# A change to a kernel

A Trainium2 kernel in raw Bass. Each change is traced through the code before it is run; then its result is given, and at the end why.

## The inputs

From the reference program:

~~~python
kernel_name = 'mk_gnn_ffn_d1_gnn_r8_95a2b8'
~~~

The reference program's inputs, by name, type and shape:

~~~text
x: float32 [12500, 256]
src: int32 [200000]
dst: int32 [200000]
edge_weight: float32 [200000]
L0_gnn_eps: float32 [1]
L0_gnn_W1: float32 [256, 256]
L0_gnn_b1: float32 [256]
L0_gnn_g1: float32 [256]
L0_gnn_be1: float32 [256]
L0_gnn_W2: float32 [256, 256]
L0_gnn_b2: float32 [256]
L0_gnn_g2: float32 [256]
L0_gnn_be2: float32 [256]
L0_ffn_W1: float32 [256, 1024]
L0_ffn_b1: float32 [1024]
L0_ffn_Wg: float32 [1024, 8]
L0_ffn_bg: float32 [8]
L0_ffn_Wd: float32 [8, 1024, 256]
L0_ffn_bd: float32 [8, 256]
~~~

## The kernel

This version passes the check below. Parts that the changes do not touch are left out, as marked.

~~~python
from contextlib import ExitStack
import concourse.bass as bass
from concourse import mybir
F32 = mybir.dt.float32
F32R = mybir.dt.float32r
F16 = mybir.dt.float16
BF16 = mybir.dt.bfloat16
I32 = mybir.dt.int32
ALU = mybir.AluOpType
ACT = mybir.ActivationFunctionType
AX = mybir.AxisListType
P = 128
N = 12500
E = 200000
D = 256
DH = D // P
HID = 1024
KC = HID // P
NE = 8
EPS = 1e-5
CH = 4
# ... lines 22 to 24 left out
LAST = NCH - 1
GT = 14
# ... lines 27 to 31 left out
NB = NBK + 1
# ... lines 33 to 35 left out
QJ = QS * RUN
VALS = 5
SORTED = VALS * QJ
BATCH = 28
# ... lines 40 to 50 left out
CX = 4
# ... lines 52 to 54 left out
CAP = -(-(N + 2 * (P - 1)) // 8) * 8
PAIRS_E = NE // 2
NOWHERE = PAIRS_E * CAP
STRAY = NOWHERE + P
REGION_ROWS = STRAY + CN
PAY_X = HID
PAY_GATE = HID + D
PAY_TOKEN = PAY_GATE + NE
PAY = PAY_TOKEN + 4
NO_TOKEN = 1 << 20
TTILES = N // P + NE
# ... lines 66 to 72 left out
        self.eng, self.sem = eng, sem
# ... lines 74 to 77 left out
    def link(self, ins):
        self.n += 1
        ins.then_inc(self.sem, 1)
        self.eng.wait_ge(self.sem, self.n)
# ... lines 82 to 85 left out
    def sb(self, name, shape, dt=F32):
        return self.ctx.enter_context(self.nc.sbuf_tensor(f"{self.phase}_{name}", shape, dt))
    def ps(self, name, shape, dt=F32):
        return self.ctx.enter_context(self.nc.psum_tensor(f"{self.phase}_{name}", shape, dt))
    def sem(self, name):
        return self.ctx.enter_context(self.nc.semaphore(f"{self.phase}_{name}"))
def later(i, by):
    return not isinstance(i, int) or i >= by
class Constants:
    def __init__(self, m):
        self.ident = m.sb("ident", [P, P])
        self.after = m.sb("after", [P, P], BF16)
# ... lines 98 to 103 left out
        self.steps = m.sem("steps")
        self.pe_turn = m.sem("pe_turn")
        self.act_turn = m.sem("act_turn")
        self.dve_turn = m.sem("dve_turn")
# ... lines 108 to 121 left out
        self.only = m.sb("only", [P, BATCH - 1 + P], BF16)
# ... lines 123 to 126 left out
        self.row = m.sb("row", [P, NG, GT, 2], BF16)
# ... lines 128 to 134 left out
def sort_edges(nc, c, k, x, src, dst, weight, gnn_eps, plain):
    with ExitStack() as ctx:
# ... lines 137 to 158 left out
        only = m.sb("only", [P, BATCH - 1 + P], I32)
        equal = m.sb("equal", [P, P])
        tiles = m.sb("tiles", [BATCH, T2, NB, 2])
        pairs = m.sb("pairs", [BATCH, T2, NB])
        upto = m.sb("upto", [BATCH, T2 + 1, NB])
        offset = m.sb("offset", [P, T2, NB, 2], F16)
        need_i = m.sb("need_i", [BATCH, NB], I32)
        need = m.sb("need", [BATCH, NB])
        base = m.sb("base", [BATCH, NB])
# ... lines 168 to 187 left out
        wide = counts.rearrange("p b f -> p (b f)").rearrange("p (g c) -> p g c", c=16)
# ... lines 189 to 200 left out
        iotas = m.sem("iotas")
# ... lines 202 to 228 left out
        act_turn = c.act_turn
        dve_turn = c.dve_turn
# ... lines 231 to 235 left out
        with nc.Block() as block:
# ... lines 237 to 277 left out
            def _(pool):
                pool.iota(ramp[:], [[1, P]], base=0, channel_multiplier=-1).then_inc(iotas, 1)
                pool.iota(line[:], [[1, P]], base=0, channel_multiplier=0).then_inc(iotas, 1)
                pool.iota(down[:], [[0, 1]], base=0, channel_multiplier=1).then_inc(iotas, 1)
                pool.iota(rev[:], [[-1, NE]], base=NE, channel_multiplier=0).then_inc(iotas, 1)
                pool.iota(of_bucket[:], [[1, NB], [0, 2]], base=0, channel_multiplier=0).then_inc(iotas, 1)
                pool.iota(of_run[:], [[1, RUNS]], base=0, channel_multiplier=0).then_inc(iotas, 1)
                pool.iota(run[:], [[P, QS]], base=0, channel_multiplier=1).then_inc(iotas, 1)
                pool.iota(only[:], [[1, BATCH - 1 + P]], base=1 - BATCH, channel_multiplier=0).then_inc(iotas, 1)
                pool.wait_ge(iotas, 8)
# ... lines 288 to 290 left out
                pool.iota(spread, [[1, BATCH], [0, P]], base=0, channel_multiplier=-1).then_inc(iotas, 1)
            @block.scalar
            def _(act):
                def keep_column(a):
                    act.wait_ge(col_done, a + 1)
                    for b in range(4):
                        tiles = min(4, GT - 4 * b)
# ... lines 298 to 305 left out
                def totals_of(i, s, before):
                    if later(i, 2):
                        act.wait_ge(stored[s], 16 * before)
                        act.sem_inc(act_turn, 1)
# ... lines 310 to 313 left out
                def turn(i, s, before):
# ... lines 315 to 320 left out
                    act.activation(std[:, s], squares[:, s], ACT.Sqrt, scale=1.0 / D, bias=eps[:, 0:1]).then_inc(std_ready, 1)
                    act.wait_ge(norm_ready, i + 1)
                    for j in range(CH):
                        ins = act.activation(xn[:, s, j, :], xt[:, s, j, :], ACT.Identity,
                                             scale=rstd[:, s, j, 0:1], bias=lift[:, s, j, 0:1])
# ... lines 326 to 343 left out
            def _(dve):
                steps = Steps(dve, steps_sem)
                dve.wait_ge(iotas, 8)
                dve.tensor_scalar(c.ident[:], ramp[:], 0.0, None, ALU.is_equal)
                dve.tensor_scalar(k.ident16[:], ramp[:], 0.0, None, ALU.is_equal).then_inc(consts, 1)
# ... lines 349 to 390 left out
                dve.wait_ge(iotas, 9)
# ... lines 392 to 394 left out
                def means(i, s):
# ... lines 396 to 400 left out
                    dve.tensor_scalar(mean[:, s], total_x[:, s], -1.0 / D, None, ALU.mult).then_inc(mean_ready, 1)
                def scales(i, s):
# ... lines 403 to 406 left out
                    dve.tensor_tensor(lift[:, s], mean[:, s], rstd[:, s], ALU.mult).then_inc(norm_ready, 1)
                def buckets(n):
                    if n >= BATCH:
                        dve.wait_ge(ranked, 2 * (n - BATCH + 1))
                    dve.tensor_tensor(hot[:, n % BATCH], k.bucket_pairs(n).unsqueeze(2).to_broadcast([P, T2, NB, 2]),
                                      k.of_bucket[:].unsqueeze(1).to_broadcast([P, T2, NB, 2]),
                                      ALU.is_equal).then_inc(hot_ready, 1)
# ... lines 414 to 418 left out
                def offsets(b):
# ... lines 420 to 436 left out
                    dve.tensor_tensor(offset[0:BATCH, :, :, 1], pairs[:], tiles[:, :, :, 0], ALU.add).then_inc(offset_ready, 1)
                def highest(n):
                    for h, (a0, a1) in enumerate(HALVES):
                        dve.wait_ge(ranked, 2 * n + h + 1)
                        dve.tensor_reduce(place[:, n % BATCH, 2 * a0:2 * a1].rearrange("p (a u) -> p a u", u=2),
                                          ranks[:, a0:a1, 0:2 * NB].rearrange("p a (b u) -> p a u b", u=2)[:, :, :, 0:NBK],
                                          AX.X, ALU.max).then_inc(reduced, 1)
# ... lines 444 to 455 left out
                def totals():
# ... lines 457 to 460 left out
                    dve.sem_inc(dve_turn, 1)
                    dve.tensor_copy(runsT[:], ranks[0:NG, 2, 0:NB]).then_inc(asked, 1)
                    dve.wait_ge(answered, 2)
                    dve.sem_inc(dve_turn, 1)
# ... lines 465 to 468 left out
                    dve.sem_inc(dve_turn, 1)
# ... lines 470 to 473 left out
                    dve.sem_inc(dve_turn, 1)
# ... lines 475 to 485 left out
                    dve.sem_inc(dve_turn, 1)
# ... lines 487 to 503 left out
                dve.sem_inc(dve_turn, 1)
# ... lines 505 to 589 left out
def send_messages(nc, c, k, plain, messages):
    SLOTS = 4
    with ExitStack() as ctx:
# ... lines 593 to 619 left out
        window_in = [m.sem(f"window_in{s}") for s in range(SLOTS)]
# ... lines 621 to 625 left out
        sent = [m.sem(f"sent{s}") for s in range(SLOTS)]
# ... lines 627 to 631 left out
        act_turn = c.act_turn
        dve_turn = c.dve_turn
# ... lines 634 to 646 left out
        with nc.Block() as block:
            @block.sync
            def _(sp):
                def group(i, s, turn):
                    base = sp.value_load(k.bases[0:1, ds(i, 1)], min_val=0, max_val=N - 1)
                    if later(i, SLOTS):
                        sp.wait_ge(rest_ready, i - SLOTS + 1)
                    sp.dma_start(window[:, s, :], plain[ds(base, P), :]).then_inc(window_in[s], 16)
                sp.wait_ge(zero_set, 1)
                end = sp.value_load(c.starts[0:1, NBK:NB], min_val=0, max_val=MAXRUNS * RUN)
                sp.dma_start(messages[ds(end, CROWS), :].rearrange("(p j) f -> p j f", p=P),
                             zeros[:].unsqueeze(1).to_broadcast([P, CJ, ROW])).then_inc(zero_out, 16)
# ... lines 659 to 661 left out
            def _(pool):
# ... lines 663 to 666 left out
                pool.wait_ge(pads_set, SLOTS)
                def group(i, s, turn):
                    pool.wait_ge(meta_ready, i + 1)
                    for q in range(QS):
# ... lines 671 to 676 left out
                        ).then_inc(sent[s], 16)
                all_groups(pool, group)
                for s in range(SLOTS):
                    pool.wait_ge(sent[s], 16 * QS * TURNS)
            @block.vector
            def _(dve):
# ... lines 683 to 685 left out
                def rows_of(i, d):
                    if later(i, 2):
                        dve.wait_ge(sorted_, i - 1)
                    wide = [P, GT, P // 2, 2]
                    dve.tensor_tensor(pairs(in_row[:, d]), k.row[:, ds(i, 1), :, :].rearrange("p o t u -> p (o t) u").unsqueeze(2).to_broadcast(wide),
                                      k.of_row[:].rearrange("p (m u) -> p m u", u=2).unsqueeze(1).to_broadcast(wide),
                                      ALU.is_equal).then_inc(in_row_ready, 1)
                def slots_of(i, d):
                    once = [P, GT, QJ // 2, 2]
                    wide = [P, GT, VALS, QJ // 2, 2]
# ... lines 696 to 702 left out
                    dve.tensor_tensor(
                        of_slot[:, d].rearrange("p t v (j u) -> p t v j u", u=2), pairs(in_slot[:]).unsqueeze(2).to_broadcast(wide),
                        k.vals[:, ds(i, 1), :, :, :].rearrange("p o t v u -> p (o t) v u").unsqueeze(3).to_broadcast(wide),
                        ALU.mult).then_inc(of_slot_ready, 1)
                def picks(i, q):
# ... lines 708 to 710 left out
                    dve.sem_inc(dve_turn, 1)
                    dve.tensor_scalar(pick[:, q * RUN:(q + 1) * RUN, :], ps_local[:, q % 2], k.down[:, 0:1], None,
                                      ALU.is_equal).then_inc(pick_ready, 1)
                def meta(i, s, d, turn):
                    dve.wait_ge(found_ready, i + 1)
                    if later(i, SLOTS):
                        dve.wait_ge(sent[s], 16 * QS * turn)
                    dve.sem_inc(dve_turn, 1)
# ... lines 719 to 822 left out
            def _(act):
                def keep(i, s, turn, q):
                    if q == 0 and later(i, SLOTS):
                        act.wait_ge(sent[s], 16 * QS * turn)
                    act.wait_ge(gathered, QS * i + q + 1)
                    act.activation(msg[:, s, q, :, 0:D], ps_msg[:, q % 2, :, :], ACT.Copy).then_inc(kept, 1)
                def take(i, d):
# ... lines 830 to 833 left out
                    act.activation(local[:, d, :], ps_found[:, 0:QJ], ACT.Copy).then_inc(local_ready, 1)
                    act.activation(found[:, d], ps_found[:, 0:SORTED].rearrange("p (v q) -> p v q", q=QJ), ACT.Copy).then_inc(found_ready, 1)
                def take_turned(i, d):
# ... lines 837 to 839 left out
                    act.activation(localT[0:QJ, d, :], ps_turned[0:QJ, 0:P], ACT.Copy).then_inc(localT_ready, 1)
                def high(i, s, turn):
# ... lines 842 to 844 left out
                    act.sem_inc(act_turn, 1)
                    act.activation(parts[:, s % 2, 0, :], window[:, s, :], ACT.Copy).then_inc(high_ready, 1)
# ... lines 847 to 864 left out
def collect(nc, c, src, dst, weight, plain, messages, hid):
    with ExitStack() as ctx:
# ... lines 867 to 902 left out
        act_turn = c.act_turn
        dve_turn = c.dve_turn
# ... lines 905 to 938 left out
        with nc.Block() as block:
# ... lines 940 to 968 left out
            def _(pool):
                general = pool.value_load(c.flag[0:1, 0:1], min_val=0, max_val=1)
                def slow_bucket(b, u, i):
                    def chunk(e, final):
                        pool.wait_ge(chunk_in, 64 if final else 48)
                        pool.sem_clear(chunk_in)
                        for t in range(GT):
                            pool.indirect_dma_start(
                                out=gathered[:, t, :], out_offset=None, in_=plain[:, :],
                                in_offset=bass.IndirectOffsetOnAxis(ap=dst_col[:, t:t + 1], axis=0),
# ... lines 979 to 987 left out
            def _(dve):
# ... lines 989 to 992 left out
                def finish(b, s, uses):
# ... lines 994 to 999 left out
                    dve.sem_inc(dve_turn, 1)
                    own_sum(dve, s, ps_sum[:, s, 0:D]).then_inc(sums_ready, 1)
                def bucket(b, u, i):
# ... lines 1003 to 1007 left out
                    for h, (j0, j1) in enumerate(HALVES):
# ... lines 1009 to 1011 left out
                        dve.sem_inc(dve_turn, 1)
                        if h == 0:
                            wide = [P, CX, P]
# ... lines 1015 to 1020 left out
                        if h == 0:
                            dve.wait_ge(high_ready, b + 1)
                            dve.sem_inc(dve_turn, 1)
# ... lines 1024 to 1106 left out
            def _(act):
                general = act.value_load(c.flag[0:1, 0:1], min_val=0, max_val=1)
                def bucket(b, u, i):
# ... lines 1110 to 1113 left out
                    act.sem_inc(act_turn, 1)
# ... lines 1115 to 1119 left out
                def keep(b, i, u):
                    act.wait_ge(turned, b + 1)
                    act.sem_inc(act_turn, 1)
                    act.activation(place(i, u), turned_sums(u % 2), ACT.Copy).then_inc(kept, 1)
                def slow_bucket(b, u, i):
                    act.wait_ge(bucket_turned, 1)
                    act.sem_clear(bucket_turned)
                    act.activation(place(i, u), turned_sums(0), ACT.Copy).then_inc(bucket_kept, 1)
# ... lines 1128 to 1132 left out
def linear(nc, c, w1, b1, g1, be1, w2, b2, g2, be2, hid, scale, shift):
    with ExitStack() as ctx:
        m = Memory(nc, ctx, "lin")
        hT = m.sb("hT", [P, 2, DH, CN])
        w_sb = m.sb("w_sb", [P, 2, DH, D])
# ... lines 1138 to 1152 left out
        act_turn = c.act_turn
        dve_turn = c.dve_turn
# ... lines 1155 to 1158 left out
        with nc.Block() as block:
            @block.sync
            def _(sp):
                for a, (w, vs) in enumerate(((w1, (b1, g1, be1)), (w2, (b2, g2, be2)))):
                    sp.dma_start(w_sb[:, a, :, :], w.rearrange("(k p) o -> p k o", p=P)).then_inc(params_in, 16)
# ... lines 1164 to 1167 left out
            def _(dve):
                steps = Steps(dve, steps_sem)
                def records(i, base):
                    dve.wait_ge(hid_ready, DH * (base + i + 1))
                    dve.sem_inc(dve_turn, 1)
# ... lines 1173 to 1176 left out
                def affine(a, sc, sh, base):
                    steps.restart()
                    records(LAST - 1, base)
                    steps.link(records(LAST, base))
# ... lines 1181 to 1186 left out
                    steps.link(dve.tensor_tensor(sc[:], tmp[:], vec[:, a, 1, :], ALU.mult))
                    steps.link(dve.tensor_tensor(tmp[:], mv[:, :, 0], sc[:], ALU.mult))
# ... lines 1189 to 1191 left out
                for a, (sc, sh) in enumerate(((sc1, sh1), (scale, shift))):
# ... lines 1193 to 1196 left out
            def _(pe):
                pe.wait_ge(params_in, 16 * 2 * (1 + 3 * DH))
                def layer1(i, s):
# ... lines 1200 to 1202 left out
                    for o in range(DH):
                        for h in range(DH):
                            ins = pe.matmul(ps_h[:, s, o, :], w_sb[:, 0, h, o * P:(o + 1) * P], columns(i, h),
                                            start=(h == 0), stop=(h == DH - 1))
                        ins.then_inc(hid_done, 1)
                def layer2(i, s):
                    pe.wait_ge(hT_ready, i + 1)
                    pe.wait_ge(hid_ready, DH * (NCH + i - 1))
                    for o in range(DH):
                        for h in range(DH):
                            ins = pe.matmul(ps_h[:, s, o, :], w_sb[:, 1, h, o * P:(o + 1) * P], hT[:, s, h, :],
# ... lines 1214 to 1226 left out
            def _(act):
                act.wait_ge(params_in, 16 * 2 * (1 + 3 * DH))
                def keep_first(i, s):
                    act.wait_ge(hid_done, DH * (i + 1))
                    act.sem_inc(act_turn, 1)
# ... lines 1232 to 1234 left out
                def keep_second(i, s):
                    for o in range(DH):
                        act.wait_ge(hid_done, DH * (NCH + i) + o + 1)
                        act.sem_inc(act_turn, 1)
                        act.activation(columns(i, o), ps_h[:, s, o, :], ACT.Identity,
                                       bias=vec[:, 1, 0, o:o + 1]).then_inc(hid_ready, 1)
                def norm(i, s):
                    act.wait_ge(hid_done, DH * (NCH + i - 1))
                    act.sem_inc(act_turn, 1)
                    for h in range(DH):
                        ins = act.activation(hT[:, s, h, :], columns(i, h), ACT.Relu,
                                             scale=sc1[:, h:h + 1], bias=sh1[:, h:h + 1])
# ... lines 1247 to 1257 left out
                with act.Fori(0, LAST // 2, 1) as i:
                    norm(2 * i + 1, 0)
                    keep_second(2 * i, 1)
                    norm(2 * i + 2, 1)
                    keep_second(2 * i + 1, 0)
# ... lines 1263 to 1269 stand in the diff
        w_hi = m.sb("w_hi", [P, DH, HID], F32R)
        w_lo = m.sb("w_lo", [P, DH, HID], F32R)
        wg_parts = m.sb("wg_parts", [P, KC, 2 * NE], F32R)
        xnT_hi = m.sb("xnT_hi", [P, 2, DH, CN], F32R)
# ... lines 1274 to 1285 left out
        pay = m.sb("pay", [P, 2, CH, PAY])
        w_in_pay = pay[:, 0].rearrange("p c f -> p (c f)")[:, 0:DH * HID].rearrange("p (k o) -> p k o", k=DH)
# ... lines 1288 to 1298 left out
        token = m.sb("token", [P, CH])
        token_i = m.sb("token_i", [P, CH], I32)
# ... lines 1301 to 1303 left out
        first_i = m.sb("first_i", [P, NE], I32)
        sign_i = m.sb("sign_i", [P, NE], I32)
        sign = m.sb("sign", [P, NE])
        place = m.sb("place", [P, CH, NE])
        where = m.sb("where", [P, CH])
        where_i = m.sb("where_i", [P, 2, CH], I32)
# ... lines 1310 to 1317 left out
        iotas = m.sem("iotas")
# ... lines 1319 to 1335 left out
        back_done = m.sem("back_done")
        back_ready = m.sem("back_ready")
        logit_done = m.sem("logit_done")
        chosen_ready = m.sem("chosen_ready")
# ... lines 1340 to 1346 stand in the diff
        steps_sem = c.steps
        PARAMS = 3 + KC
        def all_chunks(eng, chunk):
            chunk(0, 0, 0)
# ... lines 1351 to 1357 left out
        def later(i, by=1):
            return not isinstance(i, int) or i >= by
# ... lines 1360 to 1363 left out
        with nc.Block() as block:
            @block.sync
            def _(sp):
# ... lines 1367 to 1376 left out
                sp.dma_start(w_in_pay, w1.rearrange("(k p) o -> p k o", p=P)).then_inc(params_in, 16)
                sp.dma_start(wg_sb[:], wg.rearrange("(k p) o -> p k o", p=P)).then_inc(params_in, 16)
                sp.dma_start(bg_sb[:], bg.partition_broadcast(P)).then_inc(params_in, 16)
                for k in range(KC):
                    sp.dma_start(b_sb[:, k:k + 1], b1[k * P:(k + 1) * P].rearrange("(p o) -> p o", o=1)).then_inc(params_in, 16)
# ... lines 1382 to 1385 left out
                with sp.Fori(0, NE, 1) as e:
# ... lines 1387 to 1389 left out
                    sp.dma_start(expert_w[:, ds(e, 1), :, :].rearrange("p o k f -> p (o k) f"),
                                 wd.rearrange("e (k p) f -> p (e k) f", p=P)[:, ds(e * KC, KC), :]).then_inc(w_in, 16)
# ... lines 1392 to 1394 left out
            def _(pool):
                pool.iota(token_i[:], [[P, CH]], base=0, channel_multiplier=1).then_inc(iotas, 1)
                pool.iota(first_i[:], [[CAP, PAIRS_E], [CAP - 1, 2]], base=0, channel_multiplier=0).then_inc(iotas, 1)
                pool.iota(sign_i[:], [[0, PAIRS_E], [-2, 2]], base=1, channel_multiplier=0).then_inc(iotas, 1)
                def send(i, s):
                    pool.wait_ge(where_ready, i + 1)
                    pool.wait_ge(x2_copied, i + 1)
                    pool.wait_ge(back_ready, KC * (i + 1))
                    pool.sem_inc(pool_turn, 1)
                    for j in range(CH):
                        pool.indirect_dma_start(
                            out=regions[:, :],
                            out_offset=bass.IndirectOffsetOnAxis(ap=where_i[:, s, j:j + 1], axis=0),
                            in_=pay[:, s, j, :], in_offset=None,
                        ).then_inc(sent[s], 16)
                def chunk(i, s, before):
                    if later(i):
                        send(i - 1, 1 - s)
                    if later(i, 2):
                        pool.wait_ge(sent[s], 16 * CH * before)
                    pool.wait_ge(residual_ready, i + 1)
# ... lines 1416 to 1424 stand in the diff
                def second_output(i, k):
                    if k == 0 and later(i):
                        act.wait_ge(xn_turned, i)
                        act.sem_inc(act_turn, 1)
                    ins = act.activation(out2[:, k, :], hid[:, ds(i, 1), k, :].rearrange("p o n -> p (o n)"), ACT.Relu,
                                         scale=scale[:, k:k + 1], bias=shift[:, k:k + 1])
                    if k == DH - 1:
                        ins.then_inc(out2_ready, 1)
                def keep_xnT(i, s):
                    act.wait_ge(xn_turned, i + 1)
                    act.activation(xnT_hi[:, s], ps_x[:].rearrange("p c f -> p (c f)").rearrange("p (k n) -> p k n", k=DH),
                                   ACT.Copy).then_inc(xnT_hi_ready, 1)
                def keep_back(i, s, k, before):
                    if k == 0 and later(i, 2):
                        act.wait_ge(sent[s], 16 * CH * before)
                    act.wait_ge(back_done, KC * i + k + 1)
                    act.sem_inc(act_turn, 1)
                    act.activation(pay[:, s, :, k * P:(k + 1) * P], ps_b[:, k % 2, :, :], ACT.Copy).then_inc(back_ready, 1)
                def keep_logits(i):
                    act.wait_ge(logit_sum, i + 1)
                    if later(i):
                        act.wait_ge(logit_done, i)
                        act.sem_inc(act_turn, 1)
                    act.activation(gT[:], ps_g[0:2 * NE, :], ACT.Copy).then_inc(logit_kept, 1)
                def chunk(i, s, before):
                    for k in range(KC):
                        act.wait_ge(h_done, KC * i + k + 1)
                        act.sem_inc(act_turn, 1)
# ... lines 1453 to 1473 left out
            def _(dve):
# ... lines 1475 to 1478 left out
                steps.link(dve.tensor_copy(w_hi[:], w_in_pay))
                steps.link(dve.tensor_copy(wg_hi, wg_sb[:]))
                steps.link(dve.tensor_tensor(w_lo[:], w_in_pay, w_hi[:].bitcast(F32), ALU.subtract))
                steps.link(dve.tensor_tensor(wg_lo, wg_sb[:], wg_hi.bitcast(F32), ALU.subtract))
                dve.sem_inc(split, 1)
                dve.memset(pay[:, :, :, PAY_TOKEN:PAY], 0.0)
                dve.wait_ge(iotas, 3)
                steps.link(dve.tensor_copy(sign[:], sign_i[:]))
                steps.link(dve.tensor_copy(token[:], token_i[:]))
                steps.link(dve.tensor_scalar(stray[:], token[:], float(STRAY), None, ALU.add))
                steps.link(dve.tensor_copy(first[:], first_i[:]))
                wide = [P, CH, NE]
# ... lines 1491 to 1507 left out
                def guess():
                    steps.link(dve.tensor_scalar(v, mv[:, :, 1], EPS, None, ALU.add))
                    steps.link(dve.tensor_scalar(r.bitcast(I32), v.bitcast(I32), 1, None, ALU.arith_shift_right))
                    steps.link(dve.tensor_scalar(r.bitcast(I32), r.bitcast(I32), -1.0, ROOT_GUESS, ALU.mult, ALU.add))
                def closer():
                    steps.link(dve.scalar_tensor_tensor(half[:], r, -0.5, r, ALU.mult, ALU.mult))
# ... lines 1514 to 1522 left out
                def keep_xnT_rest(i, s):
                    dve.wait_ge(xnT_hi_ready, i + 1)
                    dve.sem_inc(dve_turn, 1)
                    dve.tensor_tensor(xnT_lo[:, s], ps_x[:].rearrange("p c f -> p (c f)").rearrange("p (k n) -> p k n", k=DH),
                                      xnT_hi[:, s].bitcast(F32), ALU.subtract).then_inc(xnT_ready, 1)
                def keep_rest(i, k):
                    dve.wait_ge(act_hi_ready, KC * i + k + 1)
                    dve.sem_inc(dve_turn, 1)
                    dve.tensor_tensor(act_lo[:, k % 2, :], act_h[:, k % 2, :], act_hi[:, k % 2, :].bitcast(F32),
                                      ALU.subtract).then_inc(act_lo_ready, 1)
                def choose(i, s):
# ... lines 1534 to 1546 left out
                    dve.tensor_tensor(chosen16[:], chosen[:], sign[:].unsqueeze(1).to_broadcast(wide), ALU.mult).then_inc(chosen_ready, 1)
# ... lines 1548 to 1599 left out
            def _(pe):
# ... lines 1601 to 1652 left out
                def chunk(i, s, before):
                    for k in range(KC):
# ... lines 1655 to 1658 left out
                        for q in range(DH):
# ... lines 1660 to 1663 left out
                            for w, a in ((w_hi, xnT_hi), (w_hi, xnT_lo), (w_lo, xnT_hi)):
                                ins = pe.matmul(ps_h[:, k % 2, :], w[:, q, k * P:(k + 1) * P], a[:, s, q, :],
                                                start=(q == 0 and w is w_hi and a is xnT_hi),
# ... lines 1667 to 1682 left out
                turn_back(0)
                turn_xn(0)
                all_chunks(pe, chunk)
                back(LAST, KC - 1)
                add_logits(LAST, KC - 2)
# ... lines 1688 to 1694 stand in the diff
        w_lo = m.sb("w_lo", [P, NE, KC, D], F32R)
        b_sb = m.sb("b_sb", [P, NE, D])
        w_hi = m.sb("w_hi", [P, NE, KC, D], F32R)
# ... lines 1698 to 1708 stand in the diff
        cum = m.sb("cum", [P, NE])
        sign_i = m.sb("sign_i", [P, NE], I32)
        sign = m.sb("sign", [P, NE])
        offset = m.sb("offset", [P, NE])
# ... lines 1713 to 1723 stand in the diff
        iotas = m.sem("iotas")
        none_set = m.sem("none_set")
        none_out = m.sem("none_out")
        table_ready = m.sem("table_ready")
        pay_in = [m.sem(f"pay_in{s}") for s in range(SLOTS)]
        turned = m.sem("turned")
        w_hi_ready = m.sem("w_hi_ready")
        part_ready = m.sem("part_ready")
        w_split = m.sem("w_split")
        hT_hi_ready = m.sem("hT_hi_ready")
        hT_ready = m.sem("hT_ready")
        total_ready = m.sem("total_ready")
        y_done = m.sem("y_done")
        res_ready = m.sem("res_ready")
        out_done = [m.sem(f"out_done{s}") for s in range(2)]
        pool_turn = c.pool_turn
        dve_turn = c.dve_turn
        sp_turn = c.sp_turn
        steps_sem = c.steps
        U = SLOTS
        FULL = TTILES // U
        def half_of(w, n):
            return w[:, n // 2, ds(n % 2 * (KC // 2), KC // 2), :].rearrange("p k f -> p (k f)")
        def part(n):
            return hT_hi[:, n % 2].rearrange("p k q -> p (k q)")
        def all_tiles(eng, tile):
            for u in range(U):
                tile(u, u, 0)
            with eng.Fori(1, FULL, 1) as i:
                for u in range(U):
                    tile(U * i + u, u, i)
            for u in range(TTILES - U * FULL):
                tile(U * FULL + u, u, FULL)
        def later(i, by):
            return not isinstance(i, int) or i >= by
        with nc.Block() as block:
            @block.sync
            def _(sp):
                sp.wait_ge(none_set, 1)
                for e in range(NE):
                    end = sp.value_load(ends[0:1, e:e + 1], min_val=0, max_val=NOWHERE - P)
                    sp.dma_start(regions[ds(end, P), :], none[:]).then_inc(none_out, 16)
                sp.dma_start(regions[NOWHERE:NOWHERE + P, :], none[:]).then_inc(none_out, 16)
# ... lines 1767 to 1772 stand in the diff
                        sp.sem_inc(sp_turn, 1)
                    at = sp.value_load(row_i[0:1, ds(i, 1)], min_val=0, max_val=NOWHERE)
                    sp.dma_start(pay[:, u % SLOTS, :], regions[ds(at, P), :]).then_inc(pay_in[u % SLOTS], 16)
                all_tiles(sp, tile)
# ... lines 1777 to 1784 stand in the diff
                    pool.indirect_dma_start(
                        out=out[:, :], out_offset=bass.IndirectOffsetOnAxis(ap=token[:, u % 2, :], axis=0),
                        in_=res[:, u % 2, :], in_offset=None, bounds_check=N - 1, oob_is_err=False,
                    ).then_inc(out_done[u % 2], 16)
                all_tiles(pool, tile)
                pool.wait_ge(out_done[0], 16 * ((TTILES + 1) // 2))
# ... lines 1791 to 1798 stand in the diff
                    act.activation(part(n), half_of(w_sb, n), ACT.Copy).then_inc(part_ready, 1)
                def tile(i, u, turn):
                    s = u % 2
                    act.wait_ge(turned, i + 1)
                    if later(i, 2):
                        act.wait_ge(y_done, i - 1)
                    act.activation(hT_hi[:, s], ps_t[:, s], ACT.Copy).then_inc(hT_hi_ready, 1)
                    if later(i, 2):
                        act.wait_ge(res_ready, i - 1)
                    act.activation(expd[:, s, :], pay[:, u % SLOTS, PAY_GATE:PAY_GATE + NE], ACT.Exp,
                                   accum_out=total[:, s, :]).then_inc(total_ready, 1)
                all_tiles(act, tile)
# ... lines 1811 to 1819 stand in the diff
                steps.link(dve.tensor_tensor(cum[:], cum[:], sign[:], ALU.mult))
                steps.link(dve.tensor_scalar(cum[:], cum[:], float(P - 1), None, ALU.add))
                steps.link(dve.tensor_copy(ntiles[:], cum[:]))
                steps.link(dve.tensor_scalar(ntiles[:], ntiles[:], 7, None, ALU.arith_shift_right))
                steps.link(dve.tensor_copy(ntiles_f[:], ntiles[:]))
                steps.link(dve.tensor_copy(cum[:], ntiles_f[:]))
                for e in range(1, NE):
                    steps.link(dve.tensor_tensor(cum[:, e:e + 1], cum[:, e:e + 1], cum[:, e - 1:e], ALU.add))
# ... lines 1828 to 1847 stand in the diff
                def keep_rest(i, s):
                    dve.wait_ge(hT_hi_ready, i + 1)
                    if later(i, 2):
                        dve.wait_ge(y_done, i - 1)
                    dve.sem_inc(dve_turn, 1)
                    dve.tensor_tensor(hT_lo[:, s], ps_t[:, s], hT_hi[:, s].bitcast(F32), ALU.subtract).then_inc(hT_ready, 1)
                def tile(i, u, turn):
                    s = u % 2
                    steps.restart()
                    if not isinstance(i, int) or i + 1 < TTILES:
# ... lines 1858 to 1862 left out
                    dve.sem_inc(dve_turn, 1)
                    steps.link(dve.tensor_tensor(res[:, s, :], ps_y[:, s, 0:D], b_sb[:, ds(e, 1), :].rearrange("p o f -> p (o f)"), ALU.add))
                    dve.tensor_copy(token[:, s, :], pay[:, u % SLOTS, PAY_TOKEN:PAY_TOKEN + 1])
                    dve.wait_ge(total_ready, i + 1)
                    dve.sem_inc(dve_turn, 1)
                    steps.link(dve.reciprocal(prob[:, s, :], total[:, s, :]))
                    dve.scalar_tensor_tensor(res[:, s, :], res[:, s, :], prob[:, s, :],
                                             pay[:, u % SLOTS, PAY_X:PAY_X + D], ALU.mult, ALU.add).then_inc(res_ready, 1)
                keep_rest(0, 0)
                all_tiles(dve, tile)
# ... lines 1873 to 1880 stand in the diff
                    if later(i, 2):
                        pe.wait_ge(hT_ready, i - 1)
                    for k in range(KC):
                        ins = pe.transpose(ps_t[:, s, k, :], pay[:, u % SLOTS, k * P:(k + 1) * P], c.ident[:])
                    ins.then_inc(turned, 1)
                def multiply(i, s):
                    e = pe.value_load(expert_i[0:1, ds(i, 1)], min_val=0, max_val=NE - 1)
                    pe.wait_ge(hT_ready, i + 1)
                    if later(i, 2):
                        pe.wait_ge(res_ready, i - 1)
                    for k in range(KC):
                        for h, w in ((hT_hi, w_hi), (hT_hi, w_lo), (hT_lo, w_hi)):
                            ins = pe.matmul(ps_y[:, s, 0:D], h[:, s, k, :], w[:, ds(e, 1), k, :].rearrange("p o f -> p (o f)"),
# ... lines 1894 to 1900 stand in the diff
                    for u in range(U):
                        turn_tile(U * i + u, u, i)
                        multiply(U * i + u - 1, (u - 1) % 2)
                for u in range(TTILES - U * FULL):
                    turn_tile(U * FULL + u, u, FULL)
                    multiply(U * FULL + u - 1, (u - 1) % 2)
                multiply(TTILES - 1, (TTILES - 1) % 2)
def gnn_ffn(nc, x, src, dst, edge_weight, gnn_eps, gnn_w1, gnn_b1, gnn_g1, gnn_be1, gnn_w2, gnn_b2, gnn_g2, gnn_be2,
            ffn_w1, ffn_b1, ffn_wg, ffn_bg, ffn_wd, ffn_bd, out):
    plain = nc.dram_tensor("node_rows", [NPAD, D], F32).ap()
    messages = nc.dram_tensor("messages", [(MAXRUNS + CAPR) * RUN, ROW], F32).ap()
    regions = nc.dram_tensor("regions", [REGION_ROWS, PAY], F32).ap()
    with ExitStack() as whole:
        m = Memory(nc, whole, "all")
        c = Constants(m)
# ... lines 1916 to 1921 stand in the diff
            send_messages(nc, c, k, plain, messages)
        with ExitStack() as ctx:
            nodes = Memory(nc, ctx, "nodes").sb("hid", [P, NCH, DH, CN])
            hid = nodes[:]
# ... lines 1926 to 1933 stand in the diff
def kernel(**inputs):
    import numpy as _np
    import concourse.bacc as _bacc
    from concourse.bass_utils import run_bass_kernel_spmd as _run
    nc = _bacc.Bacc("TRN2", target_bir_lowering=False, num_devices=1)
    arrays, args = {}, []
    for name in _INS:
        a = _np.ascontiguousarray(inputs[name])
        arrays[f"in_{name}_dram"] = a
        args.append(nc.dram_tensor(f"in_{name}_dram", a.shape, mybir.dt.from_np(a.dtype), kind="ExternalInput").ap())
# ... lines 1944 to 1946 left out
~~~

## The check

Each version is built for the chip and then run in the instruction-level simulator with its race detector on. The run must end, and the outputs must be finite and agree with the reference within bounds. A version can fail by a data race, a semaphore race, a deadlock, NaN or inf, wrong values, a read of memory that it has not written, or a refusal by the build. The simulator fills memory that was never written with NaN and refuses most reads of bytes that still belong to an earlier tile.

## Change 1, to the kernel above

~~~diff
--- before.py
+++ after.py
@@ -1263,7 +1263,7 @@
                 keep_second(LAST, 1)
                 act.wait_ge(var_ready, 2)
                 act.activation(std[:], tmp[:], ACT.Sqrt).then_inc(std_ready, 1)
-def gate(nc, c, x, w1, b1, wg, bg, wd, hid, expert_w, scale, shift, regions, ends):
+def gate(nc, c, x, w1, b1, wg, bg, wd, hid, expert_w, scale, shift, regions, ends, sent):
     with ExitStack() as ctx:
         m = Memory(nc, ctx, "gate")
         wg_sb = m.sb("wg_sb", [P, KC, NE])
@@ -1340,7 +1340,6 @@
         place_done = m.sem("place_done")
         where_ready = m.sem("where_ready")
         x2_copied = m.sem("x2_copied")
-        sent = [m.sem(f"sent{s}") for s in range(2)]
         act_turn = c.act_turn
         pool_turn = c.pool_turn
         dve_turn = c.dve_turn
@@ -1416,9 +1415,6 @@
                     pool.sem_inc(pool_turn, 1)
                     pool.tensor_copy(pay[:, s, :, PAY_X:PAY_X + D], x2[:, s]).then_inc(x2_copied, 1)
                 all_chunks(pool, chunk)
-                send(LAST, 0)
-                for s in range(2):
-                    pool.wait_ge(sent[s], 16 * CH * (LAST // 2 + 1 - s))
             @block.scalar
             def _(act):
                 act.wait_ge(params_in, 16 * PARAMS)
@@ -1688,7 +1684,8 @@
                 add_logits(LAST, KC - 1)
                 turn_logits(LAST)
                 count(LAST)
-def experts(nc, c, w_sb, bd, regions, ends, out):
+        return pay[:, 0], where_i[:, 0, :]
+def experts(nc, c, w_sb, bd, regions, ends, last_pay, last_where, sent, out):
     SLOTS = 6
     with ExitStack() as ctx:
         m = Memory(nc, ctx, "exp")
@@ -1698,11 +1695,14 @@
         none = m.sb("none", [P, PAY])
         tile_i = m.sb("tile_i", [P, TTILES], I32)
         tile_f = m.sb("tile_f", [P, TTILES])
-        past = m.sb("past", [P, TTILES])
         row = m.sb("row", [P, TTILES])
         expert = m.sb("expert", [P, TTILES])
         row_i = m.sb("row_i", [P, TTILES], I32)
         expert_i = m.sb("expert_i", [P, TTILES], I32)
+        index_i = m.sb("index_i", [P, NE], I32)
+        index = m.sb("index", [P, NE])
+        wide = m.sb("wide", [P, TTILES, NE])
+        past_wide = m.sb("past_wide", [P, TTILES, NE])
         first = m.sb("first", [P, NE], I32)
         ntiles = m.sb("ntiles", [P, NE], I32)
         ntiles_f = m.sb("ntiles_f", [P, NE])
@@ -1713,11 +1713,11 @@
         expd = m.sb("expd", [P, 2, NE])
         total = m.sb("total", [P, 2, 1])
         prob = m.sb("prob", [P, 2, 1])
-        pay = m.sb("pay", [P, SLOTS, PAY])
+        token = m.sb("token", [P, 2, 1], I32)
         hT_hi = m.sb("hT_hi", [P, 2, KC, P], F32R)
         hT_lo = m.sb("hT_lo", [P, 2, KC, P], F32R)
         res = m.sb("res", [P, 2, D])
-        token = m.sb("token", [P, 2, 1], I32)
+        pay = m.sb("pay", [P, SLOTS, PAY])
         ps_t = m.ps("ps_t", [P, 2, KC, P])
         ps_y = m.ps("ps_y", [P, 2, 512])
         w_in = m.sem("w_in")
@@ -1767,6 +1767,8 @@
                 sp.dma_start(b_sb[:].rearrange("p e f -> p (e f)"), bd.rearrange("e f -> (e f)").partition_broadcast(P)).then_inc(w_in, 16)
                 sp.wait_ge(none_out, 16 * (NE + 1))
                 sp.wait_ge(table_ready, 1)
+                for s in range(2):
+                    sp.wait_ge(sent[s], 16 * CH * (LAST // 2 + 1 - s))
                 def tile(i, u, turn):
                     if later(i, SLOTS):
                         sp.wait_ge(res_ready, i - SLOTS + 1)
@@ -1777,8 +1779,17 @@
             @block.gpsimd
             def _(pool):
                 pool.iota(tile_i[:], [[1, TTILES]], base=0, channel_multiplier=0).then_inc(iotas, 1)
+                pool.iota(index_i[:], [[1, NE]], base=0, channel_multiplier=0).then_inc(iotas, 1)
                 pool.iota(first[:], [[CAP, PAIRS_E], [CAP - P, 2]], base=0, channel_multiplier=0).then_inc(iotas, 1)
                 pool.iota(sign_i[:], [[0, PAIRS_E], [-2, 2]], base=1, channel_multiplier=0).then_inc(iotas, 1)
+                for j in range(CH):
+                    pool.indirect_dma_start(
+                        out=regions[:, :],
+                        out_offset=bass.IndirectOffsetOnAxis(ap=last_where[:, j:j + 1], axis=0),
+                        in_=last_pay[:, j, :], in_offset=None,
+                    ).then_inc(sent[0], 16)
+                for e in range(NE):
+                    pool.tensor_copy(w_hi[:, e], w_sb[:, e]).then_inc(w_hi_ready, 1)
                 def tile(i, u, turn):
                     pool.wait_ge(res_ready, i + 1)
                     pool.sem_inc(pool_turn, 1)
@@ -1791,8 +1802,6 @@
                 pool.wait_ge(out_done[1], 16 * (TTILES // 2))
             @block.scalar
             def _(act):
-                for e in range(NE):
-                    act.activation(w_hi[:, e], w_sb[:, e], ACT.Copy).then_inc(w_hi_ready, 1)
                 for n in range(2 * NE):
                     if n >= 2:
                         act.wait_ge(w_split, n - 1)
@@ -1811,9 +1820,14 @@
             @block.vector
             def _(dve):
                 steps = Steps(dve, steps_sem)
+                shape = [P, TTILES, NE]
+                def across(tiles):
+                    return tiles[:].unsqueeze(2).to_broadcast(shape)
+                def along(numbers):
+                    return numbers[:].unsqueeze(1).to_broadcast(shape)
                 steps.link(dve.memset(none[:], 0.0))
                 dve.memset(none[:, PAY_TOKEN:PAY_TOKEN + 1], float(NO_TOKEN)).then_inc(none_set, 1)
-                dve.wait_ge(iotas, 3)
+                dve.wait_ge(iotas, 4)
                 steps.link(dve.tensor_copy(sign[:], sign_i[:]))
                 steps.link(dve.tensor_copy(tile_f[:], tile_i[:]))
                 steps.link(dve.tensor_tensor(cum[:], ends[:], first[:], ALU.subtract))
@@ -1828,20 +1842,22 @@
                 steps.link(dve.tensor_tensor(offset[:], ntiles_f[:], cum[:], ALU.subtract))
                 steps.link(dve.tensor_tensor(offset[:], offset[:], sign[:], ALU.mult))
                 steps.link(dve.scalar_tensor_tensor(offset[:], offset[:], float(P), first[:], ALU.mult, ALU.add))
-                steps.link(dve.memset(expert[:], 0.0))
-                for e in range(NE):
-                    steps.link(dve.scalar_tensor_tensor(expert[:], tile_f[:], cum[:, e:e + 1], expert[:], ALU.is_ge, ALU.add))
-                steps.link(dve.tensor_scalar(row[:], expert[:], float(NE), float(NOWHERE), ALU.is_equal, ALU.mult))
-                for e in range(NE):
-                    way = float(P) if e % 2 == 0 else float(-P)
-                    steps.link(dve.tensor_scalar(past[:], tile_f[:], way, offset[:, e:e + 1], ALU.mult, ALU.add))
-                    steps.link(dve.scalar_tensor_tensor(past[:], expert[:], float(e), past[:], ALU.is_equal, ALU.mult))
-                    steps.link(dve.tensor_tensor(row[:], row[:], past[:], ALU.add))
-                steps.link(dve.tensor_copy(row_i[:], row[:]))
+                steps.link(dve.tensor_copy(index[:], index_i[:]))
+                steps.link(dve.tensor_tensor(wide[:], across(tile_f), along(cum), ALU.is_ge))
+                steps.link(dve.tensor_reduce(expert[:], wide[:], AX.X, ALU.add))
+                steps.link(dve.scalar_tensor_tensor(past_wide[:], across(tile_f), float(P), along(sign), ALU.mult, ALU.mult))
+                steps.link(dve.tensor_tensor(past_wide[:], past_wide[:], along(offset), ALU.add))
+                steps.link(dve.tensor_tensor(wide[:], across(expert), along(index), ALU.is_equal))
+                steps.link(dve.tensor_tensor(wide[:], wide[:], past_wide[:], ALU.mult))
+                steps.link(dve.tensor_reduce(row[:], wide[:], AX.X, ALU.add))
+                steps.link(dve.tensor_scalar(tile_f[:], expert[:], float(NE), float(NOWHERE), ALU.is_equal, ALU.mult))
+                steps.link(dve.tensor_tensor(row_i[:], row[:], tile_f[:], ALU.add))
                 steps.link(dve.tensor_scalar(expert_i[:], expert[:], float(NE - 1), None, ALU.min))
                 dve.sem_inc(table_ready, 1)
                 for n in range(2 * NE):
+                    dve.wait_ge(w_hi_ready, n // 2 + 1)
                     dve.wait_ge(part_ready, n + 1)
+                    dve.sem_inc(dve_turn, 1)
                     dve.tensor_tensor(half_of(w_lo, n), half_of(w_sb, n), part(n).bitcast(F32), ALU.subtract).then_inc(w_split, 1)
                 dve.wait_ge(w_in, 16)
                 dve.sem_inc(dve_turn, 1)
@@ -1873,8 +1889,6 @@
             @block.tensor
             def _(pe):
                 pe.wait_ge(table_ready, 1)
-                pe.wait_ge(w_hi_ready, NE)
-                pe.wait_ge(w_split, 2 * NE)
                 def turn_tile(i, u, turn):
                     s = u % 2
                     pe.wait_ge(pay_in[u % SLOTS], 16 * (turn + 1))
@@ -1894,7 +1908,11 @@
                                             start=(k == 0 and h is hT_hi and w is w_hi), stop=(k == KC - 1 and h is hT_lo))
                     ins.then_inc(y_done, 1)
                 turn_tile(0, 0, 0)
-                for u in range(1, U):
+                turn_tile(1, 1, 0)
+                pe.wait_ge(w_hi_ready, NE)
+                pe.wait_ge(w_split, 2 * NE)
+                multiply(0, 0)
+                for u in range(2, U):
                     turn_tile(u, u, 0)
                     multiply(u - 1, (u - 1) % 2)
                 with pe.Fori(1, FULL, 1) as i:
@@ -1916,6 +1934,7 @@
         ends = m.sb("ends", [P, NE], I32)
         scale = m.sb("scale", [P, DH])
         shift = m.sb("shift", [P, DH])
+        sent = [m.sem(f"sent{s}") for s in range(2)]
         with ExitStack() as ctx:
             k = Edges(Memory(nc, ctx, "edges"))
             sort_edges(nc, c, k, x, src, dst, edge_weight, gnn_eps, plain)
@@ -1926,8 +1945,8 @@
             expert_w = hid.rearrange("p c h n -> p (c h n)")[:, 0:NE * KC * D].rearrange("p (e k f) -> p e k f", e=NE, k=KC)
             collect(nc, c, src, dst, edge_weight, plain, messages, hid)
             linear(nc, c, gnn_w1, gnn_b1, gnn_g1, gnn_be1, gnn_w2, gnn_b2, gnn_g2, gnn_be2, hid, scale, shift)
-            gate(nc, c, x, ffn_w1, ffn_b1, ffn_wg, ffn_bg, ffn_wd, hid, expert_w, scale, shift, regions, ends)
-        experts(nc, c, expert_w, ffn_bd, regions, ends, out)
+            last_pay, last_where = gate(nc, c, x, ffn_w1, ffn_b1, ffn_wg, ffn_bg, ffn_wd, hid, expert_w, scale, shift, regions, ends, sent)
+        experts(nc, c, expert_w, ffn_bd, regions, ends, last_pay, last_where, sent, out)
 _INS = ['x', 'src', 'dst', 'edge_weight', 'L0_gnn_eps', 'L0_gnn_W1', 'L0_gnn_b1', 'L0_gnn_g1', 'L0_gnn_be1',
         'L0_gnn_W2', 'L0_gnn_b2', 'L0_gnn_g2', 'L0_gnn_be2', 'L0_ffn_W1', 'L0_ffn_b1', 'L0_ffn_Wg', 'L0_ffn_bg',
         'L0_ffn_Wd', 'L0_ffn_bd']
~~~

### Trace

1. Hunks in order.
- H1: `gate` gains the parameter `sent`.
- H2: the local `sent` semaphores of `gate` are removed; they move to the outer `Memory` (H14).
- H3: `send(LAST, 0)` and the two closing `pool.wait_ge(sent[s], ...)` leave the gate block.
- H4: `gate` returns `pay[:, 0]` and `where_i[:, 0, :]`; `experts` takes them as `last_pay`, `last_where`, plus `sent`.
- H5: `past` goes; `index_i`, `index`, `wide`, `past_wide` come.
- H6: `token` and the experts' `pay` swap places in allocation order.
- H7: SP waits on `sent[0]`, `sent[1]` before its tile loads.
- H8: Pool gets an iota into `index_i`, CH=4 indirect DMAs `last_pay` to `regions` on `sent[0]`, and NE=8 copies `w_sb` to `w_hi` on `w_hi_ready`.
- H9: the ACT copies into `w_hi` go.
- H10: broadcast helpers; the `iotas` wait goes from 3 to 4.
- H11: the tile table is computed through `wide`; DVE waits on `w_hi_ready` before each `w_lo` half.
- H12, H13: PE's waits on `w_hi_ready`, `w_split` move behind `turn_tile(1, 1, 0)`.
- H14, H15: outer `sent`; new calls.

2. `sent` counts. N=12500 in chunks of CH·P=512 gives 25 chunks; the line for NCH is left out, but `send(LAST, 0)` needs LAST even, which LAST=24 fits. Slot 0 serves chunks 0,2,…,24 (13), slot 1 serves 12. Gate now sends 0..23: `sent[0]` reaches 16·4·12=768, `sent[1]` 768. The four DMAs in `experts` raise `sent[0]` to 832. SP waits for 64·13=832 and 64·12=768. Both are the final totals, so they are reachable and met only by all increments. No deadlock here.

3. Waits lost with H3. `send(LAST, 0)` held waits on `where_ready`, `x2_copied`, `back_ready`. The moved DMAs have none. Their producers are DVE, Pool and ACT instructions of the gate block, so the order rests on what ends an `nc.Block()`; the Trainium skill does not say. The closing `sent` waits also went. In `chunk(24, 0, before)` Pool issues `send(23, 1)`, then waits on `sent[0]` only. So the four DMAs that read gate `pay[:, 1]` and `where_i[:, 1]` have no completion wait inside the gate block. Their first explicit wait is SP's in H7.

4. Who owns `last_pay` and `last_where` when they are read? Both come from `m.sb` in gate's `with ExitStack() as ctx`, and `return` leaves that context, so the tensors are deallocated. The `nodes` context closes as well before `experts(...)`. `experts` then allocates anew and the moved DMAs read through the old names. The question is which new tensors cover those bytes and whether they are written.

5. Sizes per partition, with B the end of the outer allocations. `hid` is 25·2·512·4 = 102400 B, at [B, B+102400). `w_sb` is its first 8·8·256·4 = 65536 B. In `experts`, `w_lo` takes 65536 B and lies over `w_sb`, `b_sb` 8192, `w_hi` 65536, ending at B+139264. Next come `none` with PAY = 1024+256+8+4 = 1292, 5168 B; six TTILES=105 rows, 2520 B; `wide` and `past_wide`, 3360 B each; small items. That ends near B+154500. `hT_hi` and `hT_lo` take 8192 each (to about B+170900), `res` 2048, `pay` 6·5168 = 31008, ending near B+204000. These positions assume tensors are placed in order of allocation, which the `part(n)` staging for `w_lo` over `w_sb` agrees with.

6. Gate layout from B+102400: `wg_sb` and small items, `w_hi` 8192, `w_lo` 8192, `wg_parts` 512, `xnT_hi` 8192, reaching about B+127800. Lines 1274 to 1285 are left out; they hold further buffers of unknown size. Gate `pay` is 2·4·5168 = 41344 B, 20672 B per slot. Slot 0 therefore starts at or above B+127800. Total usable space of about 208 KiB bounds its start from above. Step 5 shows experts tensors covering everything up to about B+204000, so `last_pay` lies under newly allocated tensors: `w_hi`, `none`, the tables, `hT_hi`/`hT_lo`, `res` or `pay`. The exact cover cannot be formed.

7. Which experts writes are ordered after the `sent[0]` DMAs? Only SP's loads into `pay` and what follows them (PE transposes, `hT_hi[:, s]` in `tile`, `hT_lo`, `res`). Not ordered: DVE `memset(none)`, the iotas, the tables, `wide`, `past_wide`, SP's `b_sb` load, ACT's `activation(part(n), ...)` into `hT_hi` (both halves, n=0,1 with no wait), and Pool's copies into `w_hi`. The Trainium skill, "DMA: Bandwidth & Descriptors", states that the completion semaphore is the ordering an author has; issuing the DMA before `tensor_copy(w_hi[:, 0], ...)` orders nothing. Moving `pay` last in H6 leaves a safe zone from about B+162700 (`hT_lo`) upward. `last_pay` is race-free only if it starts there. Then slot 0 ends at B+183400, slot 1 at B+204000, with `where_i` after it: tight, but possible. It needs about 35 KB in the lines left out; `xnT_lo`, `act_h`, `act_hi`, `act_lo`, `x2`, `out2`, `gT` are plausible for that: 8192+3·4096+8192+4096+2048 = 34816 B. So an overlap with unordered writes is not proved, and the fit is close. Bytes not yet rewritten still carry gate's `pay`, the name being read.

8. New Pool copy `w_hi[:, e]` from `w_sb[:, e]` against DVE's write of `w_lo` over the same bytes. Half n waits `w_hi_ready` ≥ n//2+1 and `part_ready` ≥ n+1. For n=0: 1; n=15: 8. Pool completes whole instructions per increment, so expert n//2 has been read. This closes. `w_hi` spans B+73728 to B+139264, over `hid` and gate weights, below both `pay` slots in the layout of step 7.

9. Operand legality. `w_hi` is F32R, written by `pool.tensor_copy` from F32; before, ACT and DVE wrote F32R. Whether GpSimd may produce it the Trainium skill does not say. `row_i` is written as I32 by a `tensor_tensor` add of exact floats. `scalar_tensor_tensor` takes two broadcast 3-D inputs, both starting at partition 0.

10. Table values. `expert` = count of e with tile ≥ cum[e]. `sign` is +1, −1 alternating, so `past_wide` = tile·128·sign + offset, as `way` gave. The one-hot by `index` selects it; expert=8 selects nothing and adds NOWHERE. `tile_f` is overwritten after its last read, every step linked. `iotas` 4 covers all four iotas. The values match.

11. New DMAs against SP's `none` writes to `regions[ds(end, P)]`. `ends` should include the last chunk's count, so the padding rows lie beyond the scattered rows. But the indirect DMA names `regions[:, :]` as output, and nothing orders it with the nine `none` DMAs: SP issues them after `none_set` only, and waits on `sent` later. Before, the closing `sent` waits separated the two. A race shows only if rows are judged by the whole pattern or really meet.

12. PE: `turn_tile(1, 1, 0)` needs `pay_in[1]` only; `multiply(0, 0)` follows both weight waits. ACT reaches `tile` after its 16 parts, DVE `keep_rest(0, 0)` after its splits. No cycle.

13. Weighing. No fault is certain from the printed lines. Counts, table and `w_hi` ordering close. The open risks all come from DMAs left in flight across the phase: freed gate buffers under unordered writes (steps 3, 7) and unordered `regions` writes (step 11). Refusal of the F32R Pool copy or of a freed tensor would come earlier but rests on the builder. The riskiest access, `last_pay`, is closed by `sp.wait_ge(sent[s], ...)` only if the layout fits to within about a kilobyte. A data race is the forecast.

Verdict before the run: it fails with a data race (chance of passing: 36 in 100).

### Result

The version failed with a data race.

~~~text
RaceCondition: Single-core race (core 0)
WRITE(exp_hT_hi) without proper synchronization with prior op READ(exp_hT_hi) which is DVE instruction #5344, but this WRITE is only synchronized with DVE instructions through #5343.
Prior Instruction I-13621 : DVE TensorTensor out=[dt.float32r@exp_w_lo_set+14336:[[16384, 128], [1, 1024]]] in=[dt.float32@nodes_hid_set+14336:[[25600, 128], [1, 1024]], dt.float32@exp_hT_hi_set:[[2048, 128], [1, 1024]]] op=AluOpType.subtract  update:S[exp_w_split]++1
Current Instruction I-13401 : ACT Activation wait:S[exp_turned]>=1 out=[dt.float32r@exp_hT_hi_set:[[2048, 128], [1, 1024]]] in=[dt.float32@exp_ps_t_set:[[2048, 128], [1, 1024]], 0, 1, 0] func=ActivationFunctionType.Copy  update:S[exp_hT_hi_ready]++1
~~~

## Why change 1 failed

Another version passed the same check. Against the failing version:

~~~diff
--- before.py
+++ after.py
@@ -1737,6 +1737,7 @@
         res_ready = m.sem("res_ready")
         out_done = [m.sem(f"out_done{s}") for s in range(2)]
         pool_turn = c.pool_turn
+        act_turn = c.act_turn
         dve_turn = c.dve_turn
         sp_turn = c.sp_turn
         steps_sem = c.steps
@@ -1808,7 +1809,11 @@
                     act.activation(part(n), half_of(w_sb, n), ACT.Copy).then_inc(part_ready, 1)
                 def tile(i, u, turn):
                     s = u % 2
+                    if not later(i, 2):
+                        act.wait_ge(w_split, 2 * NE - 1 + i)
                     act.wait_ge(turned, i + 1)
+                    if not later(i, 2):
+                        act.sem_inc(act_turn, 1)
                     if later(i, 2):
                         act.wait_ge(y_done, i - 1)
                     act.activation(hT_hi[:, s], ps_t[:, s], ACT.Copy).then_inc(hT_hi_ready, 1)
~~~

`part(n)` is `hT_hi[:, n % 2]`, so the weight split stages through the buffer that the tiles use. The prior instruction I-13621 writes `w_lo` at +14336 = 7·8·256: step n=14, which reads `hT_hi[:, 0]`. ACT's last staging wait is `act.wait_ge(w_split, n - 1)` at n=15, value 14, which covers DVE's n=0..13 only. ACT's `tile(0, ...)` then waits only on `turned` ≥ 1 and writes `hT_hi[:, 0]` (I-13401).

These ACT lines stood in the original kernel. There PE ran `pe.wait_ge(w_split, 2 * NE)` before `turn_tile(0, 0, 0)`, so `turned` ≥ 1 implied all 16 reads. The change moves that wait behind `turn_tile(1, 1, 0)` and the chain breaks. Tile 1 against n=15 in `hT_hi[:, 1]` has the same gap (from the code; not reported).

The rule: engines synchronize only through semaphores (the Trainium skill, "Trainium Architecture — The Big Picture"). A chip can be harmed: DVE's n=14 also waits for the eighth Pool copy, ACT can overwrite first, and expert 7's `w_lo` comes out wrong (not run).

The repair's `act.wait_ge(w_split, 2 * NE - 1 + i)` for tiles 0 and 1 waits for 15 and 16, covering n=14 and n=15: a cure. The passing version keeps the in-flight `sent` DMAs and the reads of freed gate buffers; its simulator pass settles nothing about them on a chip.

The trace in hindsight. The outcome was reached by a wrong cause: steps 3, 7 and 11 blamed in-flight DMAs, which the passing version keeps. Step 12 saw the moved PE waits but tested only for a cycle.

Step 13 is false twice. "No fault is certain from the printed lines": they show ACT ordered only to `w_split` 14, where tile 0 needs 15. "The open risks all come from DMAs left in flight": the reported pair is DVE and ACT on `hT_hi`.

The counts hold (832, 768, 102400 B). The build accepts the Pool F32R copy and the freed tensors. Steps 2 and 6 rested on left-out lines; steps 5 and 7 on an assumed layout and guessed sizes.

To carry over. When a wait is moved later on one engine, list every semaphore that engine now increments ahead of the wait, and check what its waiters on other engines overwrite. Include buffers reused under a helper name, as `part(n)` reuses `hT_hi`.
